# A change to a kernel

A Trainium2 kernel in raw Bass. Each change is traced through the code before it is run; then its result is given, and at the end why.

## The inputs

From the reference program:

~~~python
kernel_name = 'mk_gnn_preln_d2_gnn_r8_3482e6'
~~~

The reference program's inputs, by name, type and shape:

~~~text
x: float32 [6250, 512]
src: int32 [100000]
dst: int32 [100000]
edge_attr_4: float32 [100000, 4]
edge_attr_8: float32 [100000, 8]
L0_gnn_Wk: float32 [512, 256]
L0_gnn_bk: float32 [256]
L0_gnn_Wq: float32 [512, 256]
L0_gnn_bq: float32 [256]
L0_gnn_Wv: float32 [512, 256]
L0_gnn_bv: float32 [256]
L0_gnn_Wa: float32 [256, 512]
L0_gnn_ba: float32 [512]
L0_gnn_Wf: float32 [512, 512]
L0_gnn_bf: float32 [512]
L1_gnn_W_up0: float32 [128, 128]
L1_gnn_W_up1: float32 [128, 128]
L1_gnn_W_mlp1: float32 [8, 64]
L1_gnn_W_mlp2: float32 [64, 64]
L1_gnn_W_mlp3: float32 [64, 64]
L1_gnn_W_mlp4: float32 [64, 512]
L1_gnn_W_out0: float32 [256, 128]
L1_gnn_W_out1: float32 [256, 128]
~~~

## The kernel

This version passes the check below. Parts that the changes do not touch are left out, as marked.

~~~python
from contextlib import ExitStack
import concourse.bass as bass
from concourse import mybir
ALU = mybir.AluOpType
ACT = mybir.ActivationFunctionType
# ... lines 6 to 11 stand in the diff
H, DK = 8, 32
HD = H * DK
AW = HD + H
MUL = 128
HID = 64
# ... lines 17 to 22 stand in the diff
def node_rows(n):
    full = -(-n // P) * P + P
# ... lines 25 to 27 left out
def after(eng, sem, value):
    if not isinstance(value, int) or value > 0:
        eng.wait_ge(sem, value)
def held(eng, passed):
    eng.sem_inc(passed, 1)
def software_pipeline(eng, tiles, unroll, stages):
    rounds = tiles // unroll
    start = 1 + -(-max(lag for lag, _ in stages) // unroll)
    for t in range(start * unroll):
        for lag, stage in stages:
            if t >= lag:
                stage((t - lag) // unroll, (t - lag) % unroll)
    with eng.Fori(start, rounds) as i:
        for j in range(unroll):
# ... lines 42 to 48 stand in the diff
def by_path(eng, wide, program):
    flag = eng.value_load(wide[0:1, 0:1], min_val=0, max_val=1)
    with eng.If(flag > 0):
        program(eng, False)
    with eng.Else():
        program(eng, True)
class Space:
    def __init__(self, nc, ctx, prefix):
        self.nc, self.ctx, self.prefix = nc, ctx, prefix
    def sb(self, name, shape, dt=F32):
        return self.ctx.enter_context(self.nc.sbuf_tensor(self.prefix + name, shape, dt))
    def ps(self, name, shape):
        return self.ctx.enter_context(self.nc.psum_tensor(self.prefix + name, shape, F32))
    def sem(self, name):
        return self.ctx.enter_context(self.nc.semaphore(self.prefix + name))
def build_setup(nc, w, dram, n_rows, groups):
    half_groups = groups // 2
    with ExitStack() as ctx:
        s = Space(nc, ctx, "su_")
# ... lines 68 to 87 stand in the diff
        def _(sync):
            sync.dma_start(send[:, :, :], dram["dst_row"].rearrange("(p c) a e -> p (c a) e", c=2)).then_inc(send_in, 16)
            for t, name in enumerate(("L0_gnn_Wq", "L0_gnn_Wk", "L0_gnn_Wv")):
                sync.dma_start(w["wqkv"][:, :, t * HD:(t + 1) * HD],
                               dram[name].rearrange("(c p) n -> p c n", p=P)).then_inc(loaded, 16)
            for t, name in enumerate(("L0_gnn_bq", "L0_gnn_bk", "L0_gnn_bv")):
                sync.dma_start(w["bqkv"][:, t * HD:(t + 1) * HD],
                               dram[name].rearrange("(a n) -> a n", a=1).to_broadcast([P, HD])).then_inc(loaded, 16)
            sync.dma_start(w["bf"][:, :],
                           dram["L0_gnn_bf"].rearrange("(a n) -> a n", a=1).to_broadcast([P, D])).then_inc(loaded, 16)
            sync.dma_start(w["ba"][:, :], dram["L0_gnn_ba"].rearrange("(c p) -> p c", p=P),
# ... lines 99 to 110 stand in the diff
            act.dma_start(w["wup"][:, 0, :], dram["L1_gnn_W_up0"]).then_inc(loaded, 16)
            act.dma_start(w["wup"][:, 1, :], dram["L1_gnn_W_up1"]).then_inc(loaded, 16)
            act.dma_start(wout[:, 0:2, :], dram["L1_gnn_W_out0"].rearrange("(c p) n -> p c n", p=P)).then_inc(loaded, 16)
            act.dma_start(wout[:, 2:4, :], dram["L1_gnn_W_out1"].rearrange("(c p) n -> p c n", p=P)).then_inc(loaded, 16)
            act.wait_ge(cleared, 3)
            for half in range(2):
                lo, hi = half * HID, (half + 1) * HID
                act.dma_start(mlp4[lo:hi, :], dram["L1_gnn_W_mlp4"]).then_inc(loaded, 16)
                act.dma_start(w["mlp1"][half * RB:(half + 1) * RB, lo:hi], dram["L1_gnn_W_mlp1"]).then_inc(loaded, 16)
                act.dma_start(w["mlp2"][lo:hi, lo:hi], dram["L1_gnn_W_mlp2"]).then_inc(loaded, 16)
                for copy in range(2):
                    act.dma_start(w["mlp3"][lo:hi, half, copy * HID:(copy + 1) * HID], dram["L1_gnn_W_mlp3"]).then_inc(loaded, 16)
            act.wait_ge(loaded, 16 * N_LOADED)
        @block.gpsimd
        def _(pool):
# ... lines 126 to 132 left out
            pool.affine_select(out=w["ident"][:, :], in_=w["ident"][:, :], compare_op=ALU.not_equal, fill=1.0,
                               base=0, pattern=[[-1, P]], channel_multiplier=1).then_inc(made, 1)
            pool.affine_select(out=w["before"][:, :], in_=w["before"][:, :], compare_op=ALU.is_gt, fill=0.0,
                               base=0, pattern=[[-1, P]], channel_multiplier=1).then_inc(made, 1)
            pool.iota(spare_i[:, :], pattern=[[0, 1]], base=n_rows - P, channel_multiplier=1).then_inc(made, 1)
            pool.iota(iota_i[:, :], pattern=[[1, P]], base=0, channel_multiplier=0).then_inc(made, 1)
            pool.iota(part_i[:, :], pattern=[[0, 1]], base=0, channel_multiplier=1).then_inc(made, 1)
        @block.vector
# ... lines 141 to 163 stand in the diff
            dve.tensor_tensor(w["mlp4_lo"][:, :], mlp4[:, :], w["mlp4_hi"][:, :].bitcast(F32), ALU.subtract)
            k = (SILU_2MOM / HID ** 0.5) / (2 * MUL) ** 0.5 / 10.0
            for c, factor in enumerate((k, k / 3.0 ** 0.5, k, k)):
                dve.tensor_scalar(w["wout"][:, c, :], wout[:, c, :], factor, None, ALU.mult)
def build_project(nc, w, dram, n_rows):
    tiles = n_rows // P
    with ExitStack() as ctx:
# ... lines 171 to 181 left out
        ps_t = [s.ps(f"ps_t{j}", [P, D]) for j in range(2)]
# ... lines 183 to 187 left out
        zeroed = s.sem("zeroed")
# ... lines 189 to 192 left out
        dve_passed = s.sem("dve_passed")
        block = ctx.enter_context(nc.Block())
        @block.sync
        def _(sync):
            def load(i, j):
                t = 2 * i + j
                after(sync, h_ready, t - 1)
                after(sync, xh_ready, t - 1)
                sync.dma_start(x[:, j, :], dram["x"][t, :, :]).then_inc(x_in[j], 16)
            def clear(i, j):
# ... lines 203 to 209 stand in the diff
                sync.dma_start(dram["q_tab_t"][t, :, :], q_out[:, j, :]).then_inc(out_q[j], 16)
                after(sync, kv_ready, t + 1)
                sync.dma_start(dram["kv_tab_t"][t, :, :], kv_out[:, j, :]).then_inc(out_kv[j], 16)
            software_pipeline(sync, tiles, 2, [(0, load), (0, clear), (3, store)])
            sync.wait_ge(zeroed, 16 * (NREP + 1) * tiles)
# ... lines 215 to 218 left out
        def _(dve):
# ... lines 220 to 242 left out
        def _(act):
            def normalise(i, j):
                t = 2 * i + j
                act.wait_ge(mv_ready, t + 1)
                after(act, rstd_ready, t - 1)
                act.activation(std[:, j, :], mv[:, j, 1:2], ACT.Sqrt, bias=w["eps"][:, :]).then_inc(std_ready, 1)
                act.wait_ge(shift_ready, t + 1)
                after(act, turned, t - 1)
                after(act, xh_ready, t - 1)
                act.activation(h[:, j, :], x[:, j, :], ACT.Relu, bias=shift[:, j, :],
                               scale=rstd[:, j, :]).then_inc(h_ready, 1)
            def copy_turned(i, j):
                t = 2 * i + j
                act.wait_ge(turned, t + 1)
                after(act, multiplied, t - 1)
                act.copy(hT[:, j, :], ps_t[j][:, :]).then_inc(hT_ready, 1)
            software_pipeline(act, tiles, 2, [(0, normalise), (0, copy_turned)])
        @block.gpsimd
        def _(pool):
            def add_residual(i, j):
                t = 2 * i + j
                pool.wait_ge(h_ready, t + 1)
                pool.tensor_tensor(w["xh"][:, t, :], x[:, j, :], h[:, j, :], ALU.add).then_inc(xh_ready, 1)
            software_pipeline(pool, tiles, 2, [(0, add_residual)])
        @block.tensor
        def _(pe):
            def turn(i, j):
                t = 2 * i + j
                pe.wait_ge(h_ready, t + 1)
                after(pe, hT_ready, t - 1)
                for c in range(D // P):
                    last = pe.transpose(ps_t[j][:, c * P:(c + 1) * P], h[:, j, c * P:(c + 1) * P], w["ident"][:, :])
                last.then_inc(turned, 1)
            def multiply(i, j):
                t = 2 * i + j
                pe.wait_ge(hT_ready, t + 1)
                after(pe, q_ready, t - 1)
                after(pe, kv_ready, t - 1)
                for c in range(D // P):
                    pe.matmul(ps_q[j][:, :], hT[:, j, c * P:(c + 1) * P], w["wqkv"][:, c, 0:HD],
                              start=(c == 0), stop=(c == D // P - 1))
                for c in range(D // P):
                    last = pe.matmul(ps_kv[j][:, :], hT[:, j, c * P:(c + 1) * P], w["wqkv"][:, c, HD:3 * HD],
                                     start=(c == 0), stop=(c == D // P - 1))
                last.then_inc(multiplied, 1)
            software_pipeline(pe, tiles, 2, [(0, turn), (1, multiply)])
def build_attention(nc, w, dram, n_edges):
    tiles = n_edges // P
    G2 = 2 * U
    with ExitStack() as ctx:
        s = Space(nc, ctx, "at_")
        recv = s.sb("recv", [P, 2, U], I32)
        send = s.sb("send", [P, 2, U], I32)
# ... lines 296 to 307 left out
        first = s.sb("first", [P, U])
        off = s.sb("off", [P, U])
        row_f = s.sb("row_f", [P, U])
        row = [[s.sb(f"row{b}{u}", [P, 1], I32) for u in range(U)] for b in range(2)]
        sums = s.sb("sums", [P, 2, U, AW])
# ... lines 313 to 316 left out
        gathered = [s.sem(f"gathered{b}") for b in range(2)]
# ... lines 318 to 324 left out
        block = ctx.enter_context(nc.Block())
# ... lines 326 to 481 left out
        def _(sync):
            by_path(sync, w["wide"], sync_program)
        @block.gpsimd
        def _(pool):
            by_path(pool, w["wide"], pool_program)
        @block.vector
        def _(dve):
            by_path(dve, w["wide"], vector_program)
        @block.scalar
        def _(act):
            by_path(act, w["wide"], scalar_program)
        @block.tensor
        def _(pe):
            by_path(pe, w["wide"], tensor_program)
def build_update(nc, w, dram, n_rows):
    tiles = n_rows // P
    with ExitStack() as ctx:
        s = Space(nc, ctx, "up_")
        part = s.sb("part", [P, 2, NREP, AW])
        tot = s.sb("tot", [P, 2, AW])
# ... lines 502 to 529 left out
        dve_passed = s.sem("dve_passed")
        block = ctx.enter_context(nc.Block())
        @block.sync
        def _(sync):
            def load(i, j):
                t = 2 * i + j
                after(sync, tot_ready, t - 1)
                for r in range(NREP):
                    sync.dma_start(part[:, j, r, :], dram["att_sum_t"][r][t, :, :]).then_inc(part_in[j], 16)
            def store(i, j):
# ... lines 540 to 546 stand in the diff
        def _(dve):
            def normalise_sums(i, j):
                t = 2 * i + j
                dve.wait_ge(part_in[j], 16 * NREP * (i + 1))
                dve.tensor_tensor(tot[:, j, :], part[:, j, 0, :], part[:, j, 1, :], ALU.add).then_inc(tot_ready, 1)
# ... lines 552 to 563 left out
            def add_residual(i, j):
# ... lines 565 to 568 left out
                dve.scalar_tensor_tensor(out=w["xh"][:, t, :], in0=dense[:, j, :], scalar=0.0, in1=w["xh"][:, t, :],
                                         op0=ALU.max, op1=ALU.add).then_inc(x2_ready, 1)
# ... lines 571 to 580 left out
                dve.scalar_tensor_tensor(out=shift[:, j, :], in0=mv[:, j, 0:1], scalar=-1.0, in1=rstd[:, j, :],
                                         op0=ALU.mult, op1=ALU.mult).then_inc(shift_ready, 1)
            def copy_turned(i, j):
                t = 2 * i + j
# ... lines 585 to 591 stand in the diff
                t = 2 * i + j
                act.wait_ge(a_turned, t + 1)
                after(act, multiplied1, t - 1)
                act.copy(aT[:, j, :, :].rearrange("p c n -> p (c n)"), ps_a[:, :]).then_inc(aT_ready, 1)
            def relu1(i, j):
# ... lines 597 to 602 left out
            def norm(i, j):
# ... lines 604 to 611 left out
                act.activation(h[:, j, 1:4, :], w["xh"][:, t, MUL:D].rearrange("p (u m) -> p m u", m=3), ACT.Relu,
                               bias=shift[:, j, :], scale=rstd[:, j, :]).then_inc(h_ready, 1)
            def copy_s(i, j):
                t = 2 * i + j
# ... lines 616 to 622 stand in the diff
                t = 2 * i + j
                pe.wait_ge(a_ready, t + 1)
                after(pe, aT_ready, t)
                for c in range(2):
                    last = pe.transpose(ps_a[:, c * P:(c + 1) * P], a[:, j, c * P:(c + 1) * P], w["ident"][:, :])
                last.then_inc(a_turned, 1)
            def layer1(i, j):
# ... lines 630 to 632 left out
                for o in range(4):
                    for c in range(2):
                        last = pe.matmul(ps_1[j][:, o * P:(o + 1) * P], w["wa"][:, c, o * P:(o + 1) * P], aT[:, j, c, :],
                                         start=(c == 0), stop=(c == 1))
                last.then_inc(multiplied1, 1)
            def layer2(i, j):
# ... lines 639 to 641 left out
                for c in range(4):
                    last = pe.matmul(ps_2[j][:, :], r1T[:, j, c, :], w["wf"][:, c, :], start=(c == 0), stop=(c == 3))
                last.then_inc(multiplied2, 1)
            def turn_h(i, j):
# ... lines 646 to 648 left out
                for c in range(4):
                    last = pe.transpose(ps_h[:, c * P:(c + 1) * P], h[:, j, c, :], w["ident"][:, :])
                last.then_inc(h_turned, 1)
            def up(i, j):
                t = 2 * i + j
                pe.wait_ge(hT_ready, t + 1)
                after(pe, s_ready, t - 1)
                for c in range(4):
# ... lines 657 to 663 stand in the diff
    with ExitStack() as ctx:
        s = Space(nc, ctx, "ms_")
        send = s.sb("send", [P, 2, U], I32)
        recv = s.sb("recv", [P, 2, U], I32)
        recv_row = s.sb("recv_row", [P, 2, U, P], I32)
# ... lines 669 to 674 left out
        node = s.sb("node", [P, G2, 4, MUL])
# ... lines 676 to 681 stand in the diff
        off = s.sb("off", [P, U])
        row_f = s.sb("row_f", [P, U])
        row = [s.sb(f"row{n}", [P, 1], I32) for n in range(G2)]
# ... lines 685 to 691 stand in the diff
        ps_m = [s.ps(f"ps_m{n}", [P, MW]) for n in range(2)]
        idx_in = [s.sem(f"idx_in{b}") for b in range(2)]
        mlp_in = [s.sem(f"mlp_in{b}") for b in range(2)]
        gathered = [s.sem(f"gathered{n}") for n in range(G2)]
        names = ("scattered", "place_ready", "to_ready", "earlier_ready", "rank_ready", "first_ready", "off_ready",
# ... lines 697 to 703 left out
        block = ctx.enter_context(nc.Block())
        def sync_program(sync, windowed):
            def load(i, slot):
# ... lines 707 to 711 left out
                held(sync, sync_passed)
                sync.dma_start(radial[:, b, :], dram["radial"][g, :, :]).then_inc(mlp_in[b], 16)
                if windowed:
                    after(sync, place_ready, g - 1)
# ... lines 716 to 725 stand in the diff
                sync.dma_start(recv[:, b, :], dram["dst_col"][g, :, :]).then_inc(idx_in[b], 16)
                sync.dma_start(y[:, b, :, :].rearrange("p u k -> p (u k)"), dram["y"][g, :, :]).then_inc(idx_in[b], 16)
                if not windowed:
                    sync.dma_start(recv_row[:, b, :, :].rearrange("p u j -> p (u j)"),
                                   dram["dst_row"][g, :, :].to_broadcast([P, U * P])).then_inc(idx_in[b], 16)
            software_pipeline(sync, tiles, G2, [(0, load)])
        def indices_in(eng, i, b, windowed):
            eng.wait_ge(idx_in[b], (48 if windowed else 64) * (i + 1))
        def pool_program(pool, windowed):
            def gather(i, slot):
# ... lines 736 to 740 left out
                held(pool, pool_passed)
                pool.indirect_dma_start(node[:, slot, :, :].rearrange("p m c -> p (m c)"), None, dram["s_tab"],
                                        bass.IndirectOffsetOnAxis(ap=send[:, b, u:u + 1], axis=0)).then_inc(gathered[slot], 16)
            def add_to_rows(i, slot):
                k = G2 * i + slot
# ... lines 746 to 752 stand in the diff
                    return
                b = slot // U
                g = 2 * i + b
                pool.wait_ge(sums_ready, 2 * (g + 1))
# ... lines 757 to 763 stand in the diff
                pool.wait_ge(scattered, 16 * tiles // U)
            else:
                software_pipeline(pool, tiles, G2, [(0, gather), (5, add_to_rows)])
                pool.wait_ge(scattered, 16 * tiles)
        def vector_program(dve, windowed):
            def receivers(i, slot):
                if slot % U:
                    return
# ... lines 772 to 784 stand in the diff
                b = slot // U
                g = 2 * i + b
                indices_in(dve, i, b, windowed)
                after(dve, summed, U * (g - 1))
                dve.tensor_tensor(to[:, b, :, :], recv_row[:, b, :, :],
# ... lines 790 to 809 left out
            def split_h3(i, slot):
# ... lines 811 to 820 left out
            def dots(i, slot):
# ... lines 822 to 831 left out
                after(dve, prods_ready, k - 1)
                dve.scalar_tensor_tensor(out=dot[:, j, :], in0=node[:, slot, 3, :], scalar=y[:, b, u, 3:4], in1=dot2[:, :],
                                         op0=ALU.mult, op1=ALU.add).then_inc(dot_ready, 1)
            def products(i, slot):
# ... lines 836 to 851 stand in the diff
            def silu(i, slot):
# ... lines 853 to 858 left out
                if layer == 0:
                    act.activation(h1[:, :], ps_h[n % 2][:, 0:2 * P], ACT.Silu, scale=float(RB) ** -0.5).then_inc(h1_ready, 1)
                elif layer == 1:
                    act.activation(h2[:, :], ps_h[n % 2][:, 0:2 * P], ACT.Silu,
                                   scale=SILU_2MOM * float(HID) ** -0.5).then_inc(h2_ready, 1)
                else:
# ... lines 865 to 879 stand in the diff
                b = slot // U
                g = 2 * i + b
# ... lines 882 to 889 stand in the diff
                after(act, scattered, 16 * (k - 1))
                for half in range(2):
# ... lines 892 to 898 stand in the diff
            def mlp(i, slot):
# ... lines 900 to 918 left out
            def weigh(i, slot):
# ... lines 920 to 929 left out
            def add_up(i, slot):
# ... lines 931 to 956 stand in the diff
        @block.gpsimd
        def _(pool):
            by_path(pool, w["wide"], pool_program)
        @block.vector
        def _(dve):
            by_path(dve, w["wide"], vector_program)
        @block.scalar
        def _(act):
            by_path(act, w["wide"], scalar_program)
        @block.tensor
        def _(pe):
            by_path(pe, w["wide"], tensor_program)
def build_output(nc, w, dram, n_rows):
    tiles = n_rows // P
# ... lines 971 to 1042 stand in the diff
        return nc.dram_tensor(name, shape, dt, kind="Internal").ap()
    dram["q_tab"] = scratch("q_tab", (n_rows, HD))
# ... lines 1045 to 1055 stand in the diff
        s = Space(nc, ctx, "w_")
        w = {
            "xh": s.sb("xh", [P, n_rows // P, D]),
# ... lines 1059 to 1061 left out
            "mlp4_hi": s.sb("mlp4_hi", [P, 4 * MUL], F32R),
            "mlp4_lo": s.sb("mlp4_lo", [P, 4 * MUL], F32R),
            "wout": s.sb("wout", [P, 4, MUL]),
            "ident": s.sb("ident", [P, P]),
            "before": s.sb("before", [P, P]),
# ... lines 1067 to 1073 stand in the diff
        }
        with ExitStack() as first_layer:
# ... lines 1076 to 1089 left out
                    "zeros": s.sb("zeros", [P, MW]),
# ... lines 1091 to 1100 left out
def layout(inputs):
# ... lines 1102 to 1105 left out
    n_rows, n_edges = node_rows(n), edge_rows(e)
    groups = n_edges // (U * P)
# ... lines 1108 to 1130 left out
    arrays, n_rows, n_edges = layout(inputs)
    nc = bacc.Bacc("TRN2", target_bir_lowering=False, num_devices=1)
    dram, by_name = {}, {}
    for name, a in arrays.items():
        by_name[f"in_{name}"] = a
        dram[name] = nc.dram_tensor(f"in_{name}", a.shape, mybir.dt.from_np(a.dtype), kind="ExternalInput").ap()
# ... lines 1137 to 1140 left out
~~~

## The check

Each version is built for the chip and then run in the instruction-level simulator with its race detector on. The run must end, and the outputs must be finite and agree with the reference within bounds. A version can fail by a data race, a semaphore race, a deadlock, NaN or inf, wrong values, a read of memory that it has not written, or a refusal by the build. The simulator fills memory that was never written with NaN and refuses most reads of bytes that still belong to an earlier tile.

## Change 1, to the kernel above

~~~diff
--- before.py
+++ after.py
@@ -6,6 +6,7 @@
 AX = mybir.AxisListType
 F32 = mybir.dt.float32
 F32R = mybir.dt.float32r
+BF16 = mybir.dt.bfloat16
 I32 = mybir.dt.int32
 P = 128
 D = 512
@@ -17,6 +18,7 @@
 RB = 8
 MW = 8 * MUL
 U = 4
+SPAN = 32
 NREP = 2
 EPS = 1e-5
 SILU_2MOM = 1.679177
@@ -42,7 +44,7 @@
             for lag, stage in stages:
                 back = (j - lag) // unroll
                 stage(i + back if back else i, (j - lag) % unroll)
-    for t in range(tiles, tiles + max(lag for lag, _ in stages)):
+    for t in range(rounds * unroll, tiles + max(lag for lag, _ in stages)):
         for lag, stage in stages:
             if t - lag < tiles:
                 stage((t - lag) // unroll, (t - lag) % unroll)
@@ -68,20 +70,28 @@
         mlp4 = s.sb("mlp4", [P, 4 * MUL])
         wout = s.sb("wout", [P, 4, MUL])
         send = s.sb("send", [half_groups, 2, U * P], I32)
-        least = s.sb("least", [half_groups, 2])
-        most = s.sb("most", [half_groups, 2])
-        least_i = s.sb("least_i", [half_groups, 2], I32)
-        span_i = s.sb("span_i", [half_groups, 2], I32)
-        spans = s.sb("spans", [1, groups], I32)
+        least = s.sb("least", [half_groups, 2, U])
+        most = s.sb("most", [half_groups, 2, U])
+        base = s.sb("base", [half_groups, 2])
+        base_i = s.sb("base_i", [half_groups, 2], I32)
+        from_base = s.sb("from_base", [half_groups, 2, U])
+        offset = s.sb("offset", [half_groups, 2, U])
+        offset_i = s.sb("offset_i", [half_groups, 2, U], I32)
+        start = s.sb("start", [half_groups, 2, U])
+        span_i = s.sb("span_i", [half_groups, 2, U], I32)
+        spans = s.sb("spans", [1, groups * U], I32)
         widest = s.sb("widest", [1, 1])
+        base_f = s.sb("base_f", [P, groups])
         iota_i = s.sb("iota_i", [P, P], I32)
         part_i = s.sb("part_i", [P, 1], I32)
         part_f = s.sb("part_f", [P, 1])
         spare_i = s.sb("spare_i", [P, 1], I32)
-        loaded, cleared, made, send_in, least_ready, most_ready, base_ready, span_ready, base_out, base_in, \
-            widest_ready, window_ready, split = (s.sem(n) for n in (
-                "loaded", "cleared", "made", "send_in", "least_ready", "most_ready", "base_ready", "span_ready",
-                "base_out", "base_in", "widest_ready", "window_ready", "split"))
+        (loaded, cleared, made, send_in, tiles_ready, base_ready, base_i_ready, from_base_ready, offset_ready,
+         offset_i_ready, start_ready, span_ready, base_out, base_in, widest_ready, window_ready,
+         split) = (s.sem(n) for n in (
+             "loaded", "cleared", "made", "send_in", "tiles_ready", "base_ready", "base_i_ready", "from_base_ready",
+             "offset_ready", "offset_i_ready", "start_ready", "span_ready", "base_out", "base_in", "widest_ready",
+             "window_ready", "split"))
         block = ctx.enter_context(nc.Block())
         N_LOADED = 3 + 3 + 4 + 2 + 2 + 2 + 4 + 4
         @block.sync
@@ -99,12 +109,17 @@
                            allow_slow_non_contiguous=True).then_inc(loaded, 16)
             sync.dma_start(w["wa"][:, :, :], dram["L0_gnn_Wa"].rearrange("(c p) n -> p c n", p=P)).then_inc(loaded, 16)
             sync.dma_start(w["wf"][:, :, :], dram["L0_gnn_Wf"].rearrange("(c p) n -> p c n", p=P)).then_inc(loaded, 16)
-            sync.wait_ge(base_ready, 1)
-            sync.dma_start(dram["base"].rearrange("a (p c) -> (a p) c", c=2), least_i[:, :]).then_inc(base_out, 16)
-            sync.wait_ge(span_ready, 1)
-            sync.dma_start(dram["span"].rearrange("a (p c) -> (a p) c", c=2), span_i[:, :]).then_inc(base_out, 16)
-            sync.wait_ge(base_out, 32)
+            sync.wait_ge(base_i_ready, 1)
+            sync.dma_start(dram["base"].rearrange("a (p c) -> (a p) c", c=2), base_i[:, :]).then_inc(base_out, 16)
+            for name, tile, ready in (("offset", offset_i, offset_i_ready), ("start", start, start_ready),
+                                      ("span", span_i, span_ready)):
+                sync.wait_ge(ready, 1)
+                sync.dma_start(dram[name].rearrange("a (p c) -> (a p) c", c=2 * U),
+                               tile[:, :, :].rearrange("p c u -> p (c u)")).then_inc(base_out, 16)
+            sync.wait_ge(base_out, 64)
             sync.dma_start(w["base"][:, :], dram["base"].to_broadcast([P, groups])).then_inc(base_in, 16)
+            sync.dma_start(w["start"][:, :], dram["start"].to_broadcast([P, groups * U])).then_inc(base_in, 16)
+            sync.dma_start(w["offset"][:, :], dram["offset"]).then_inc(base_in, 16)
             sync.dma_start(spans[:, :], dram["span"]).then_inc(base_in, 16)
         @block.scalar
         def _(act):
@@ -141,23 +156,34 @@
         def _(dve):
             dve.memset(w["eps"][:, :], EPS)
             dve.wait_ge(send_in, 16)
-            dve.tensor_reduce(least[:, :], send[:, :, :], AX.X, ALU.min).then_inc(least_ready, 1)
-            dve.tensor_reduce(most[:, :], send[:, :, :], AX.X, ALU.max).then_inc(most_ready, 1)
-            dve.wait_ge(least_ready, 1)
-            dve.tensor_copy(least_i[:, :], least[:, :]).then_inc(base_ready, 1)
-            dve.wait_ge(most_ready, 1)
-            dve.tensor_tensor(span_i[:, :], most[:, :], least[:, :], ALU.subtract).then_inc(span_ready, 1)
+            by_tile = send[:, :, :].rearrange("p c (u e) -> p c u e", u=U)
+            dve.tensor_reduce(least[:, :, :], by_tile, AX.X, ALU.min).then_inc(tiles_ready, 1)
+            dve.tensor_reduce(most[:, :, :], by_tile, AX.X, ALU.max).then_inc(tiles_ready, 1)
+            dve.wait_ge(tiles_ready, 2)
+            dve.tensor_reduce(base[:, :], least[:, :, :], AX.X, ALU.min).then_inc(base_ready, 1)
+            dve.wait_ge(base_ready, 1)
+            dve.tensor_copy(base_i[:, :], base[:, :]).then_inc(base_i_ready, 1)
+            group_base = base[:, :].unsqueeze(2).to_broadcast([half_groups, 2, U])
+            dve.tensor_tensor(from_base[:, :, :], least[:, :, :], group_base, ALU.subtract).then_inc(from_base_ready, 1)
+            dve.wait_ge(from_base_ready, 1)
+            dve.tensor_scalar(offset[:, :, :], from_base[:, :, :], float(P - SPAN), None, ALU.min).then_inc(offset_ready, 1)
+            dve.wait_ge(offset_ready, 1)
+            dve.tensor_copy(offset_i[:, :, :], offset[:, :, :]).then_inc(offset_i_ready, 1)
+            dve.tensor_tensor(start[:, :, :], offset[:, :, :], group_base, ALU.add).then_inc(start_ready, 1)
+            dve.wait_ge(start_ready, 1)
+            dve.tensor_tensor(span_i[:, :, :], most[:, :, :], start[:, :, :], ALU.subtract).then_inc(span_ready, 1)
             dve.wait_ge(made, 8)
             dve.tensor_copy(w["spare_f"][:, :], spare_i[:, :])
             dve.tensor_copy(w["iota_f"][:, :], iota_i[:, :])
             dve.tensor_copy(part_f[:, :], part_i[:, :]).then_inc(window_ready, 1)
-            dve.wait_ge(base_in, 32)
-            dve.tensor_copy(w["first_of"][:, :], w["base"][:, :]).then_inc(window_ready, 1)
+            dve.memset(w["zero"][:, :], 0.0)
+            dve.wait_ge(base_in, 64)
+            dve.tensor_copy(base_f[:, :], w["base"][:, :]).then_inc(window_ready, 1)
             dve.tensor_reduce(widest[:, :], spans[:, :], AX.X, ALU.max).then_inc(widest_ready, 1)
             dve.wait_ge(window_ready, 2)
-            dve.tensor_scalar(w["node_of"][:, :], w["first_of"][:, :], part_f[:, 0:1], None, ALU.add).then_inc(window_ready, 1)
+            dve.tensor_scalar(w["node_of"][:, :], base_f[:, :], part_f[:, 0:1], None, ALU.add).then_inc(window_ready, 1)
             dve.wait_ge(widest_ready, 1)
-            dve.tensor_scalar(w["wide"][:, :], widest[:, :], float(P), None, ALU.is_ge)
+            dve.tensor_scalar(w["wide"][:, :], widest[:, :], float(SPAN), None, ALU.is_ge)
             dve.wait_ge(loaded, 16 * N_LOADED)
             dve.tensor_copy(w["mlp4_hi"][:, :], mlp4[:, :]).then_inc(split, 1)
             dve.wait_ge(split, 1)
@@ -203,7 +229,7 @@
                 t = 2 * i + j
                 for table in dram["att_sum_t"]:
                     sync.dma_start(table[t, :, :], w["zeros"][:, 0:AW]).then_inc(zeroed, 16)
-                sync.dma_start(dram["msg_sum_t"][t, :, :], w["zeros"][:, :]).then_inc(zeroed, 16)
+                sync.dma_start(dram["msg_rows_t"][t, :, :], w["zeros"][:, :]).then_inc(zeroed, 16)
             def store(i, j):
                 t = 2 * i + j
                 after(sync, q_ready, t + 1)
@@ -540,7 +566,7 @@
                 t = 2 * i + j
                 sync.wait_ge(s_ready, t + 1)
                 sync.dma_start(dram["s_tab_t"][t, :, :], s_out[:, j, :]).then_inc(out_s[j], 16)
-            software_pipeline(sync, tiles, 2, [(0, load), (6, store)])
+            software_pipeline(sync, tiles, 2, [(0, load), (8, store)])
             for j in range(2):
                 sync.wait_ge(out_s[j], 16 * tiles // 2)
         @block.vector
@@ -585,7 +611,7 @@
                 dve.wait_ge(h_turned, t + 1)
                 after(dve, multiplied3, t - 1)
                 dve.tensor_copy(hT[:, j, :], ps_h[:, :]).then_inc(hT_ready, 1)
-            software_pipeline(dve, tiles, 2, [(0, normalise_sums), (2, add_residual), (3, copy_turned)])
+            software_pipeline(dve, tiles, 2, [(5, copy_turned), (0, normalise_sums), (3, add_residual)])
         @block.scalar
         def _(act):
             def copy_aT(i, j):
@@ -616,7 +642,7 @@
                 act.wait_ge(multiplied3, t + 1)
                 after(act, out_s[j], 16 * i)
                 act.mul(s_out[:, j, :], ps_s[j][:, :], float(MUL) ** -0.5).then_inc(s_ready, 1)
-            software_pipeline(act, tiles, 2, [(0, copy_aT), (1, relu1), (2, norm), (4, copy_s)])
+            software_pipeline(act, tiles, 2, [(3, norm), (6, copy_s), (1, copy_aT), (2, relu1)])
         @block.tensor
         def _(pe):
             def turn_a(i, j):
@@ -657,7 +683,7 @@
                     last = pe.matmul(ps_s[j][:, c * P:(c + 1) * P], hT[:, j, c * P:(c + 1) * P],
                                      w["wup"][:, min(c, 1), :], start=True, stop=True)
                 last.then_inc(multiplied3, 1)
-            software_pipeline(pe, tiles, 2, [(0, turn_a), (1, layer1), (2, layer2), (3, turn_h), (4, up)])
+            software_pipeline(pe, tiles, 2, [(5, turn_h), (6, up), (3, layer2), (1, turn_a), (2, layer1)])
 def build_messages(nc, w, dram, n_edges):
     tiles = n_edges // P
     G2 = 2 * U
@@ -676,6 +702,8 @@
         to = s.sb("to", [P, 2, U, P])
         to_y = s.sb("to_y", [P, 2, U, 4, P])
         place = s.sb("place", [P, 2, U])
+        near = s.sb("near", [P, 2, U, SPAN])
+        near_y = s.sb("near_y", [P, 2, U, 4, SPAN])
         earlier = s.sb("earlier", [P, U, P])
         rank = s.sb("rank", [P, U])
         first = s.sb("first", [P, U])
@@ -685,7 +713,7 @@
         dot1 = s.sb("dot1", [P, MUL])
         dot2 = s.sb("dot2", [P, MUL])
         dot = s.sb("dot", [P, 2, MUL])
-        prods = s.sb("prods", [P, 2, 6, MUL])
+        prods = s.sb("prods", [P, 2, 8, MUL])
         sums = s.sb("sums", [P, 2, MW])
         ps_h = [s.ps(f"ps_h{n}", [P, U * P]) for n in range(2)]
         ps_w = [s.ps(f"ps_w{n}", [P, 4 * MUL]) for n in range(2)]
@@ -716,10 +744,11 @@
                 else:
                     after(sync, row_f_ready, g - 1)
                 held(sync, sync_passed)
-                after(sync, to_y_ready, 4 * U * (g - 1) if windowed else g - 1)
+                after(sync, to_y_ready, g - 1)
                 held(sync, sync_passed)
-                after(sync, dot_ready, U * (g - 1))
-                held(sync, sync_passed)
+                if not windowed:
+                    after(sync, dot_ready, U * (g - 1))
+                    held(sync, sync_passed)
                 for u in range(U):
                     after(sync, gathered[U * b + u], 16 * i)
                 sync.dma_start(send[:, b, :], dram["src_col"][g, :, :]).then_inc(idx_in[b], 16)
@@ -746,7 +775,7 @@
                 pool.wait_ge(sums_ready, 2 * (k + 1))
                 after(pool, scattered, 16 * k)
                 held(pool, pool_passed)
-                pool.indirect_dma_start(dram["msg_sum"], bass.IndirectOffsetOnAxis(ap=row[slot][:, :], axis=0),
+                pool.indirect_dma_start(dram["msg_rows"], bass.IndirectOffsetOnAxis(ap=row[slot][:, :], axis=0),
                                         sums[:, slot % 2, :], None, compute_op=ALU.add).then_inc(scattered, 16)
             def add_to_window(i, slot):
                 if slot % U != U - 1:
@@ -757,7 +786,7 @@
                 after(pool, scattered, 16 * g)
                 held(pool, pool_passed)
                 first_node = pool.value_load(w["base"][0:1, bass.ds(g, 1)], min_val=0, max_val=w["last_base"])
-                pool.dma_start(dram["msg_sum"][bass.ds(first_node, P), :], sums[:, b, :],
+                pool.dma_start(dram["msg_cols"][:, bass.ds(first_node * 8, MW)], sums[:, b, :],
                                accum_op=ALU.add).then_inc(scattered, 16)
             if windowed:
                 software_pipeline(pool, tiles, G2, [(0, gather), (G2, add_to_window)])
@@ -772,13 +801,16 @@
                 b = slot // U
                 g = 2 * i + b
                 indices_in(dve, i, b, windowed)
-                dve.tensor_scalar(place[:, b, :], recv[:, b, :], w["first_of"][:, bass.ds(g, 1)], None,
+                dve.tensor_tensor(place[:, b, :], recv[:, b, :], w["start"][:, bass.ds(g * U, U)],
                                   ALU.subtract).then_inc(place_ready, 1)
                 dve.wait_ge(place_ready, g + 1)
+                after(dve, to_y_ready, g - 1)
+                dve.tensor_tensor(near[:, b, :, :], w["iota_f"][:, 0:SPAN].unsqueeze(1).to_broadcast([P, U, SPAN]),
+                                  place[:, b, :].unsqueeze(2).to_broadcast([P, U, SPAN]), ALU.is_equal).then_inc(to_ready, 1)
+                dve.wait_ge(to_ready, g + 1)
                 after(dve, summed, U * (g - 1))
-                after(dve, to_y_ready, 4 * U * (g - 1))
-                dve.tensor_tensor(to[:, b, :, :], w["iota_f"][:, :].unsqueeze(1).to_broadcast([P, U, P]),
-                                  place[:, b, :].unsqueeze(2).to_broadcast([P, U, P]), ALU.is_equal).then_inc(to_ready, 1)
+                dve.tensor_tensor(near_y[:, b, :, :, :], near[:, b, :, :].unsqueeze(2).to_broadcast([P, U, 4, SPAN]),
+                                  y[:, b, :, :].unsqueeze(3).to_broadcast([P, U, 4, SPAN]), ALU.mult).then_inc(to_y_ready, 1)
             def shared_receivers(i, slot):
                 if slot % U:
                     return
@@ -836,16 +868,22 @@
                 j = slot % 2
                 k = G2 * i + slot
                 dve.wait_ge(weighed, k + 1)
+                if windowed:
+                    dve.wait_ge(gathered[slot], 16 * (i + 1))
                 after(dve, summed, k - 1)
                 wts = ps_w[j][:, :].rearrange("p (w c) -> p w c", c=MUL)
                 dve.tensor_tensor(prods[:, j, 0:5:4, :], wts[:, 0:2, :],
                                   node[:, slot, 0:1, :].to_broadcast([P, 2, MUL]), ALU.mult)
                 dve.tensor_tensor(prods[:, j, 1:4, :], wts[:, 2:3, :].to_broadcast([P, 3, MUL]),
                                   node[:, slot, 1:4, :], ALU.mult)
-                dve.wait_ge(dot_ready, k + 1)
-                dve.tensor_tensor(prods[:, j, 5, :], wts[:, 3, :], dot[:, j, :], ALU.mult).then_inc(prods_ready, 1)
+                if windowed:
+                    dve.tensor_tensor(prods[:, j, 5:8, :], wts[:, 3:4, :].to_broadcast([P, 3, MUL]),
+                                      node[:, slot, 1:4, :], ALU.mult).then_inc(prods_ready, 1)
+                else:
+                    dve.wait_ge(dot_ready, k + 1)
+                    dve.tensor_tensor(prods[:, j, 5, :], wts[:, 3, :], dot[:, j, :], ALU.mult).then_inc(prods_ready, 1)
             if windowed:
-                software_pipeline(dve, tiles, G2, [(2, receivers), (3, split_h3), (4, dots), (5, products)])
+                software_pipeline(dve, tiles, G2, [(2, receivers), (3, split_h3), (5, products)])
             else:
                 software_pipeline(dve, tiles, G2, [(3, shared_receivers), (3, split_h3), (4, dots), (5, products)])
         def scalar_program(act, windowed):
@@ -865,15 +903,6 @@
                     after(act, parts_ready, g - 1)
                     act.activation(h3[:, b, :], ps_h[n % 2][:, :], ACT.Silu,
                                    scale=SILU_2MOM * float(HID) ** -0.5).then_inc(h3_ready, 1)
-            def times_y(i, slot):
-                b, u = slot // U, slot % U
-                g = 2 * i + b
-                if u == 0:
-                    act.wait_ge(to_ready, g + 1)
-                    indices_in(act, i, b, windowed)
-                    after(act, summed, U * (g - 1))
-                for m in range(4):
-                    act.mul(to_y[:, b, u, m, :], to[:, b, u, :], y[:, b, u, m:m + 1]).then_inc(to_y_ready, 1)
             def copy_group(i, slot):
                 if slot % U != U - 1:
                     return
@@ -882,8 +911,8 @@
                 act.wait_ge(summed, U * (g + 1))
                 after(act, scattered, 16 * (g - 1))
                 for half in range(2):
-                    act.copy(sums[:, b, half * D:(half + 1) * D],
-                             ps_m[b][:, half * D:(half + 1) * D]).then_inc(sums_ready, 1)
+                    act.copy(sums[:, b, :].rearrange("p (n k) -> p k n", k=8)[:, half * 4:(half + 1) * 4, :],
+                             ps_m[b][:, half * D:(half + 1) * D].rearrange("p (k n) -> p k n", k=4)).then_inc(sums_ready, 1)
             def copy_tile(i, slot):
                 k = G2 * i + slot
                 act.wait_ge(summed, k + 1)
@@ -892,7 +921,7 @@
                     act.copy(sums[:, slot % 2, half * D:(half + 1) * D],
                              ps_m[slot % 2][:, half * D:(half + 1) * D]).then_inc(sums_ready, 1)
             if windowed:
-                software_pipeline(act, tiles, G2, [(0, silu), (3, times_y), (6, copy_group)])
+                software_pipeline(act, tiles, G2, [(0, silu), (6, copy_group)])
             else:
                 software_pipeline(act, tiles, G2, [(0, silu), (6, copy_tile)])
         def tensor_program(pe, windowed):
@@ -931,26 +960,42 @@
                 b, u, j = slot // U, slot % U, slot % 2
                 g = 2 * i + b
                 k = G2 * i + slot
-                if windowed:
-                    pe.wait_ge(to_y_ready, 4 * (k + 1))
-                elif u == 0:
+                if u == 0:
                     pe.wait_ge(to_y_ready, g + 1)
                 pe.wait_ge(prods_ready, k + 1)
-                if windowed:
-                    bank, opens, closes = ps_m[b], u == 0, u == U - 1
-                    if u == 0:
-                        after(pe, sums_ready, 2 * (g - 1))
-                else:
-                    bank, opens, closes = ps_m[j], True, True
-                    after(pe, sums_ready, 2 * (k - 1))
-                pe.matmul(bank[:, 0:4 * MUL], to_y[:, b, u, 0, :],
-                          prods[:, j, 0:4, :].rearrange("p m c -> p (m c)"), start=opens, stop=closes)
+                after(pe, sums_ready, 2 * (k - 1))
+                pe.matmul(ps_m[j][:, 0:4 * MUL], to_y[:, b, u, 0, :],
+                          prods[:, j, 0:4, :].rearrange("p m c -> p (m c)"), start=True, stop=True)
                 for m in range(3):
-                    pe.matmul(bank[:, (4 + m) * MUL:(5 + m) * MUL], to_y[:, b, u, 1 + m, :], prods[:, j, 4, :],
-                              start=opens and m == 0, stop=closes, skip_group_check=True)
-                pe.matmul(bank[:, 7 * MUL:8 * MUL], to[:, b, u, :], prods[:, j, 5, :],
-                          start=False, stop=closes, skip_group_check=True).then_inc(summed, 1)
-            software_pipeline(pe, tiles, G2, [(0, mlp), (5, weigh), (6, add_up)])
+                    pe.matmul(ps_m[j][:, (4 + m) * MUL:(5 + m) * MUL], to_y[:, b, u, 1 + m, :], prods[:, j, 4, :],
+                              start=True, stop=True)
+                pe.matmul(ps_m[j][:, 7 * MUL:8 * MUL], to[:, b, u, :], prods[:, j, 5, :],
+                          start=True, stop=True).then_inc(summed, 1)
+            def add_up_window(i, slot):
+                b, u, j = slot // U, slot % U, slot % 2
+                g = 2 * i + b
+                k = G2 * i + slot
+                if u == 0:
+                    after(pe, sums_ready, 2 * (g - 1))
+                    for half in range(2):
+                        pe.matmul(ps_m[b][:, half * D:(half + 1) * D], w["zero"][:, 0:P], w["zero"][:, :],
+                                  start=True, stop=False, skip_group_check=True)
+                    pe.wait_ge(to_y_ready, g + 1)
+                offset = pe.value_load(w["offset"][0:1, bass.ds(k, 1)], min_val=0, max_val=P - SPAN)
+                pe.wait_ge(prods_ready, k + 1)
+                blocks = ps_m[b][:, :].rearrange("p (k n) -> p k n", k=8)
+                def add(first, count, product, ys):
+                    return pe.matmul(blocks[:, first:first + count, bass.ds(offset, SPAN)], prods[:, j, product, :],
+                                     near_y[:, b, u, ys:ys + count, :], start=False, stop=(u == U - 1),
+                                     skip_group_check=True)
+                for block_of_row in range(4):
+                    add(block_of_row, 1, block_of_row, 0)
+                add(4, 3, 4, 1)
+                for m in range(3):
+                    last = add(7, 1, 5 + m, 1 + m)
+                last.then_inc(summed, 1)
+            add_up_stage = add_up_window if windowed else add_up
+            software_pipeline(pe, tiles, G2, [(0, mlp), (5, weigh), (6, add_up_stage)])
         @block.sync
         def _(sync):
             by_path(sync, w["wide"], sync_program)
@@ -971,72 +1016,89 @@
     TERMS = [((0, 0), (7, 1)), ((4, 2), (1, 3)), ((5, 2), (2, 3)), ((6, 2), (3, 3))]
     with ExitStack() as ctx:
         s = Space(nc, ctx, "ou_")
-        tot = s.sb("tot", [P, 2, MW])
+        tot = s.sb("tot", [P, 4, MW])
         totT = s.sb("totT", [P, 2, MW])
         out = s.sb("out", [P, 2, D])
         ps_t = [s.ps(f"ps_t{n}", [P, D]) for n in range(4)]
-        ps_o = [s.ps(f"ps_o{j}", [P, D]) for j in range(2)]
-        tot_in = [s.sem(f"tot_in{n}") for n in range(2)]
+        ps_o = [s.ps(f"ps_o{n}", [P, D]) for n in range(4)]
+        tot_in = [s.sem(f"tot_in{n}") for n in range(4)]
         stored = [s.sem(f"stored{j}") for j in range(2)]
         turned, totT_ready, multiplied, out_ready = (s.sem(n) for n in (
             "turned", "totT_ready", "multiplied", "out_ready"))
-        dve_passed = s.sem("dve_passed")
         block = ctx.enter_context(nc.Block())
-        @block.sync
-        def _(sync):
-            def load(i, j):
-                t = 2 * i + j
-                after(sync, turned, 2 * (t - 1))
-                sync.dma_start(tot[:, j, :], dram["msg_sum_t"][t, :, :]).then_inc(tot_in[j], 16)
-            def store(i, j):
-                t = 2 * i + j
+        def sync_program(sync, windowed):
+            def load(i, n):
+                t = 4 * i + n
+                if windowed:
+                    after(sync, multiplied, t - 3)
+                    sync.dma_start(tot[:, n, :], dram["msg_cols"][:, bass.ds(t * MW, MW)]).then_inc(tot_in[n], 16)
+                else:
+                    after(sync, turned, 2 * (t - 3))
+                    sync.dma_start(tot[:, n, :], dram["msg_rows_t"][t, :, :]).then_inc(tot_in[n], 16)
+            def store(i, n):
+                t = 4 * i + n
                 sync.wait_ge(out_ready, 2 * (t + 1))
-                sync.dma_start(dram["out_t"][t, :, :], out[:, j, :]).then_inc(stored[j], 16)
-            software_pipeline(sync, tiles, 2, [(0, load), (4, store)])
+                sync.dma_start(dram["out_t"][t, :, :], out[:, n % 2, :]).then_inc(stored[n % 2], 16)
+            software_pipeline(sync, tiles, 4, [(0, load), (4, store)])
             for j in range(2):
                 sync.wait_ge(stored[j], 16 * tiles // 2)
-        @block.vector
-        def _(dve):
-            def add_residual(i, j):
-                t = 2 * i + j
+        def vector_program(dve, windowed):
+            def add_residual(i, n):
+                t = 4 * i + n
                 dve.wait_ge(multiplied, t + 1)
-                after(dve, stored[j], 16 * i)
-                dve.tensor_tensor(out[:, j, 0:MUL], ps_o[j][:, 0:MUL], w["xh"][:, t, 0:MUL], ALU.add).then_inc(out_ready, 1)
-                dve.tensor_tensor(out[:, j, MUL:D].rearrange("p (v m) -> p m v", m=3),
-                                  ps_o[j][:, MUL:D].rearrange("p (m v) -> p m v", m=3),
+                after(dve, stored[n % 2], 16 * (2 * i + n // 2))
+                dve.tensor_tensor(out[:, n % 2, 0:MUL], ps_o[n][:, 0:MUL], w["xh"][:, t, 0:MUL],
+                                  ALU.add).then_inc(out_ready, 1)
+                dve.tensor_tensor(out[:, n % 2, MUL:D].rearrange("p (v m) -> p m v", m=3),
+                                  ps_o[n][:, MUL:D].rearrange("p (m v) -> p m v", m=3),
                                   w["xh"][:, t, MUL:D].rearrange("p (v m) -> p m v", m=3), ALU.add).then_inc(out_ready, 1)
-            software_pipeline(dve, tiles, 2, [(0, add_residual)])
-        @block.scalar
-        def _(act):
-            def copy_turned(i, j):
-                t = 2 * i + j
+            software_pipeline(dve, tiles, 4, [(0, add_residual)])
+        def scalar_program(act, windowed):
+            def copy_turned(i, n):
+                t = 4 * i + n
                 for half in range(2):
                     act.wait_ge(turned, 2 * t + half + 1)
                     after(act, multiplied, t - 1)
-                    act.copy(totT[:, j, half * D:(half + 1) * D], ps_t[2 * j + half][:, :]).then_inc(totT_ready, 1)
-            software_pipeline(act, tiles, 2, [(0, copy_turned)])
-        @block.tensor
-        def _(pe):
-            def turn(i, j):
-                t = 2 * i + j
-                pe.wait_ge(tot_in[j], 16 * (i + 1))
+                    act.copy(totT[:, n % 2, half * D:(half + 1) * D], ps_t[2 * (n % 2) + half][:, :]).then_inc(totT_ready, 1)
+            if not windowed:
+                software_pipeline(act, tiles, 4, [(0, copy_turned)])
+        def tensor_program(pe, windowed):
+            def turn(i, n):
+                t = 4 * i + n
+                pe.wait_ge(tot_in[n], 16 * (i + 1))
                 after(pe, totT_ready, 2 * (t - 1))
                 for half in range(2):
                     for c in range(4):
-                        last = pe.transpose(ps_t[2 * j + half][:, c * P:(c + 1) * P],
-                                            tot[:, j, half * D + c * P:half * D + (c + 1) * P], w["ident"][:, :])
+                        last = pe.transpose(ps_t[2 * (n % 2) + half][:, c * P:(c + 1) * P],
+                                            tot[:, n, half * D + c * P:half * D + (c + 1) * P], w["ident"][:, :])
                     last.then_inc(turned, 1)
-            def multiply(i, j):
-                t = 2 * i + j
-                pe.wait_ge(totT_ready, 2 * (t + 1))
-                after(pe, out_ready, 2 * (t - 1))
-                for n, terms in enumerate(TERMS):
+            def multiply(i, n):
+                t = 4 * i + n
+                if windowed:
+                    pe.wait_ge(tot_in[n], 16 * (i + 1))
+                    by_block = tot[:, n, :].rearrange("p (r k) -> p k r", k=8)
+                else:
+                    pe.wait_ge(totT_ready, 2 * (t + 1))
+                    by_block = totT[:, n % 2, :].rearrange("p (k r) -> p k r", k=8)
+                after(pe, out_ready, 2 * (t - 3))
+                for o, terms in enumerate(TERMS):
                     for a, (block_of_row, weight) in enumerate(terms):
-                        last = pe.matmul(ps_o[j][:, n * MUL:(n + 1) * MUL],
-                                         totT[:, j, block_of_row * P:(block_of_row + 1) * P],
+                        last = pe.matmul(ps_o[n][:, o * MUL:(o + 1) * MUL], by_block[:, block_of_row, :],
                                          w["wout"][:, weight, :], start=(a == 0), stop=(a == 1))
                 last.then_inc(multiplied, 1)
-            software_pipeline(pe, tiles, 2, [(0, turn), (1, multiply)])
+            software_pipeline(pe, tiles, 4, [(0, multiply)] if windowed else [(0, turn), (1, multiply)])
+        @block.sync
+        def _(sync):
+            by_path(sync, w["wide"], sync_program)
+        @block.vector
+        def _(dve):
+            by_path(dve, w["wide"], vector_program)
+        @block.scalar
+        def _(act):
+            by_path(act, w["wide"], scalar_program)
+        @block.tensor
+        def _(pe):
+            by_path(pe, w["wide"], tensor_program)
 def build(nc, dram, n_rows, n_edges):
     groups = n_edges // (U * P)
     def scratch(name, shape, dt=F32):
@@ -1045,11 +1107,15 @@
     dram["kv_tab"] = scratch("kv_tab", (n_rows, 2 * HD))
     dram["s_tab"] = scratch("s_tab", (n_rows, D))
     dram["att_sum"] = [scratch(f"att_sum{r}", (n_rows, AW)) for r in range(NREP)]
-    dram["msg_sum"] = scratch("msg_sum", (n_rows, MW))
+    msg_sum = scratch("msg_sum", (n_rows * MW,))
+    dram["msg_rows"] = msg_sum.rearrange("(n k) -> n k", k=MW)
+    dram["msg_cols"] = msg_sum.rearrange("(c k) -> c k", c=P)
     dram["base"] = scratch("base", (1, groups), I32)
-    dram["span"] = scratch("span", (1, groups), I32)
+    dram["offset"] = scratch("offset", (1, groups * U), I32)
+    dram["start"] = scratch("start", (1, groups * U))
+    dram["span"] = scratch("span", (1, groups * U), I32)
     by_tile = "(t p) n -> t p n"
-    for name in ("q_tab", "kv_tab", "s_tab", "msg_sum", "out"):
+    for name in ("q_tab", "kv_tab", "s_tab", "msg_rows", "out"):
         dram[name + "_t"] = dram[name].rearrange(by_tile, p=P)
     dram["att_sum_t"] = [table.rearrange(by_tile, p=P) for table in dram["att_sum"]]
     with ExitStack() as ctx:
@@ -1067,7 +1133,9 @@
             "iota_f": s.sb("iota_f", [P, P]),
             "spare_f": s.sb("spare_f", [P, 1]),
             "base": s.sb("base", [P, groups], I32),
-            "first_of": s.sb("first_of", [P, groups]),
+            "start": s.sb("start", [P, groups * U]),
+            "offset": s.sb("offset", [1, groups * U], I32),
+            "zero": s.sb("zero", [P, 4 * MUL], BF16),
             "node_of": s.sb("node_of", [P, groups]),
             "wide": s.sb("wide", [1, 1], I32),
             "last_base": n_rows - P,
~~~

### Trace

1. Hunks in order.
- Constants `BF16` and `SPAN = 32`; `software_pipeline` tail range.
- `build_setup`: per-tile `least`, `most`, `offset`, `start`, `span_i`, four DMAs out and four in, `w["zero"]`, and the `wide` threshold.
- `build_project`: clears `msg_rows_t`. `build_update`: stage lags and order change, store lag 8.
- `build_messages`: `near`, `near_y`, `prods` with 8 rows, sync waits, `msg_cols`, `receivers`, `products`; `times_y` and windowed `dots` removed; `copy_group` interleaves; new `add_up_window`.
- `build_output`: unroll 4, four `tot` and four `ps_o`, two paths.
- `build`: flat `msg_sum` with two views, and the new `w` entries.

2. Pipeline tail. With 10 tiles and unroll 4, `rounds` = 2. With lag 0 the prologue covers trips 0..3, the loop 4..7, and the tail starts at 8 instead of 10, so trips 8 and 9 run. With tiles a multiple of the unroll, the range is the old one. Could the prologue run beyond `tiles`? The update needs start = 1 + 8/2 = 5, so 10 trips, and the output needs 8. The tile count depends on omitted lines and on the input; nothing printed shows it too small.

3. Setup. `tiles_ready` gets two increments and is waited for at 2. `base` is waited for through `base_ready`, `from_base`, `offset` and `start` likewise, so no same-engine read comes without a wait. Sync waits for each tile before its DMA; `base_out` 64 = 4×16, `base_in` 64 = 4×16. The DRAM view with c = 8 puts groups 2p and 2p+1 on row p, which matches `p (c u)`. `window_ready` 2 is one increment from `part_f` and one from `base_f`. `w["zero"]` is written before the block ends and first read two phases later.

4. Window arithmetic. `offset` = min(least − base, 96), at least 0 since base is the group's least. `start` ≤ least, so place ≥ 0. `wide` is 0 only if most − start < 32, so place ≤ 31. Base is at most `n_rows - P` as before. Wider tiles take the other path, which stays correct.

5. Is `first_of` still read? Every printed reader is replaced. The attention body is left out, so this cannot be settled there.

6. Update order. At trip T, DVE runs copy_turned(T-5), normalise_sums(T), add_residual(T-3). ACT runs norm(T-3), copy_s(T-6), copy_aT(T-1), relu1(T-2). PE runs turn_h(T-5), up(T-6), layer2(T-3), turn_a(T-1), layer1(T-2). Tile x advances at trips 0, 1, 1, 2, 2, 3, 3, 3, 5, 5, 6, 6, 8. Is there a cycle within a trip? norm(T-3) leads ACT and waits for add_residual(T-3), which needs layer2(T-3), which needs relu1(T-3) from trip T-1; PE's two leading stages need norm(T-5) and copy_turned(T-6), both from earlier trips. norm(x) may need turn_h(x-2), which is first on PE in the same trip and needs norm(x-2) and copy_turned(x-3), both from earlier trips. copy_s(x) needs store(x-2), issued at trip x+6, behind load(x+6), which needs normalise_sums(x+4). No cycle.

7. Could the new order lose an implied WAR order on `a[j]`? Formerly add_residual(x-3) implied turn_a(x-1). Now copy_turned(x-5) runs just before normalise_sums(x) and implies that PE reached turn_h(x-5), behind turn_a(x-2). For x = 2 neither version had such cover, so the omitted lines must hold an explicit wait. For `shift`, copy_turned(T-5) precedes add_residual(T-3), covering the norm two tiles earlier.

8. Receivers, g = 0, 1, 2. place(2) reuses slot 0; near(0) has ended since DVE waited `to_ready` 1. near(2) waits `to_y_ready` ≥ 1, so near_y(0) has ended. near_y(2) waits `summed` ≥ 4, group 0 on PE. Sync overwrites `y` and `recv` after `to_y_ready` ≥ g-1. The only dropped wait, `dot_ready`, guarded the read of `y` by `dots`, which no longer runs. PE needs `to_y_ready` ≥ g+1 at u = 0. The operands have three free dims, [4, 4, 32].

9. Products. The `gathered[slot]` wait replaces the one in `dots`. A second gather into the slot must be held by a wait in omitted lines; the passing code already read `node` in `products` after `dots`, so that wait has to cover `prods_ready`. Rows 5..7 hold w3·node_m, multiplied by y_m and summed into block 7: the same sum as w3·dot.
`prods[j]` reuse waits `summed` ≥ k-1, so tile k-2 is done.

10. PSUM in `add_up_window`. `ps_m[b]` is 4 KiB, two banks; blocks 0..3 in the first and 4..7 in the second, `add(4, 3, ...)` inside the second. Do 32 columns at a run-time offset accumulate on stale bits? The Trainium skill's PSUM page says a first matmul clears the bank's bits and sets those of columns it writes. The zero matmul covers all 512 columns and 128 partitions of each bank, so every later `start=False` adds to zero. Offset ≤ 96 keeps each slice in its block. Banks total 2+2+4 = 8. Stationary `prods` [P,128] gives channels on output partitions, moving `near_y` gives nodes.

11. Bank reuse. At u = 0 PE waits `sums_ready` ≥ 2(g-1), so ACT has copied group g-2. ACT reads `ps_m[b]` after `summed` = 4(g+1), while PE writes the other pair. Timing: receivers(g) at trip 4g+2 needs tile 4g-5, added at trip 4g+1. copy_group(g) at 4g+9 needs the window of g-2, issued at 4g+3. No cycle.

12. DRAM layout. `msg_cols` row = channel, column = node·8 + block. `copy_group` writes `sums` as (n k), matching. The largest access ends at (n_rows-128)·8+1024 = n_rows·8. Zero fill through `msg_rows_t` covers the same bytes and is waited for. Accumulates are serialised by `scattered` ≥ 16g.

13. Output. Load t waits `multiplied` ≥ t-3, so tile t-4 has released `tot[n]`; the other path waits `turned` ≥ 2(t-3). `ps_o[n]` waits `out_ready` ≥ 2(t-3). `out[n % 2]` waits `stored` ≥ 16·(2i + n//2): for t = 6 that is 48, stores 0, 2, 4. load(t) precedes store(t-4) but needs only residual(t-8), which needs store(t-10). No cycle. Banks 4+4 = 8. `by_block` steps 8 elements from `tot` and gives lhsT[channel, node]. ACT has an empty windowed body, harmless by the printed helper.

14. Space: messages grow by about 6 KiB, output by 8 KiB, plus `start`, `offset` and `zero`. The total cannot be formed from the printed lines.

15. No printed line yields a fault. The riskiest new access is the PE accumulation at a loaded offset, closed by the two zero matmuls and `max_val=P - SPAN`. The remaining risks are the hidden attention use of `first_of` and the tile count. The forecast is a pass.

Verdict before the run: it passes the check (chance of passing: 80 in 100).

### Result

The version passed the check.

## Why change 1 passed

A near version deadlocked:

~~~text
DeadlockException: Deadlock detected!
simulate(): machine quiescent with 5 timeline(s) still parked — deadlock:
  Core 0: DVE waits for SP, SP waits for DVE.
  The program has branches, so an instruction said to be still to come may never run.
  Core 0: DVE is stuck at I-9341 (FusedRegOps, just before kernel.py:1050): ou_stored0 (Sem231) is 352 and must be >= 368. SP I-8151 (DMACopy, kernel.py:1041) would add 16, but SP is stuck at it; 1 more instruction would add to it.
[cut]
~~~

From that version to this one:

~~~diff
--- before.py
+++ after.py
@@ -45,5 +45,5 @@
                 back = (j - lag) // unroll
                 stage(i + back if back else i, (j - lag) % unroll)
-    for t in range(tiles, tiles + max(lag for lag, _ in stages)):
+    for t in range(rounds * unroll, tiles + max(lag for lag, _ in stages)):
         for lag, stage in stages:
             if t - lag < tiles:
~~~

The fragile place is `build_output`, where the unroll goes from 2 to 4. `software_pipeline` runs `eng.Fori(start, rounds)` with `rounds = tiles // unroll`, so its loop ends at trip `rounds * unroll`. The tail now begins there: `for t in range(rounds * unroll, ...)`.

The near version began it at `tiles`. Its message fits 50 node tiles (inferred, since the count is not printed). Then `rounds` is 12, the loop covers trips 0 to 47 and the tail covers 50 to 53, so trips 48 and 49 run on no engine. Stores have lag 4, so stores 44 and 45 vanish.

After stores 0, 2, ..., 42, `ou_stored0` is 22×16 = 352. Residual 46 (i = 11, n = 2) waits for 16·(22 + 1) = 368. SP is at store 46, which waits for `out_ready` from that residual, and besides it only store 48 would still add to the semaphore. All of this agrees with the message.

The changed line restores both trips. The kernel before change 1 kept the old range, but its node phases unrolled by 2, and 50 is even, so nothing was skipped. The deciding rule comes from the code: every trip from 0 to `tiles` plus the largest lag must be issued once. The message confirms it.

On a chip. No chip run of this version is shown, and a pass in the simulator leaves that open.

The trace in hindsight. The forecast was right. Step 2 decided it: in its example of 10 tiles and unroll 4 the tail "starts at 8 instead of 10, so trips 8 and 9 run". Step 15 nevertheless named the accumulation at a loaded offset as the riskiest place, and step 13 never ran the output with a remainder.

Two statements are false. Step 3, "first read two phases later": messages come four phases after setup, behind projection, attention and update. Step 14, "messages grow by about 6 KiB": `near` 1024, `near_y` 4096 and `prods` 2048 add up to 7168 bytes, or 7 KiB.

Steps 7 and 9 leaned on waits in left-out lines. The pass settles, for this input in the simulator, the doubts about `first_of`, space and the tile count.

To carry over. When a change raises the unroll of a software-pipelined loop, run the last trips with a tile count that the new unroll does not divide, and check that the tail starts where the unrolled loop ends.
